# Reworked kernel tail: a third batch summed through the tensor engine, new PSUM banks for those sums, reordered last steps on the scalar, vector and tensor engines, and a split final adjacency load

A Trainium2 kernel in raw Bass, reviewed for correctness before it was run.

## The reference

~~~python
import numpy as np
import jax
import jax.numpy as jnp
def _softmax(x, axis=-1):
    return jax.nn.softmax(x, axis=axis)
def _gelu(x):
    return jax.nn.gelu(x, approximate=True)
def _silu(x):
    return jax.nn.silu(x)
def _sigmoid(x):
    return jax.nn.sigmoid(x)
def _layernorm(x, axis=-1, eps=1e-5):
    m = jnp.mean(x, axis=axis, keepdims=True)
    v = jnp.var(x, axis=axis, keepdims=True)
    return (x - m) / jnp.sqrt(v + eps)
def _scatter_add(tgt, idx, src, axis=0):
    return tgt.at[idx].add(src)
def _segment_sum(src, seg, n):
    return jax.ops.segment_sum(src, seg, n)
kernel_name = 'mk_adj_preln_d1_adj_128_10e8f1'
def setup_inputs(seed: int = 0):
    np.random.seed(seed)
    _w = jnp.asarray
    def _rec_inputs():
        import jax
        import jax.numpy as jnp
        _gk = jax.random.key(seed)
        x = -0.000929 + 1 * jax.random.normal(jax.random.fold_in(_gk, 1), (8192, 128), jnp.float32)
        _a = jax.random.bernoulli(jax.random.fold_in(_gk, 2), 0.000488281, (8192, 8192))
        adj = _a.astype(jnp.int32)
        return x, adj
    x, adj = _rec_inputs()
    def _L0_gnn_setup():
        import jax, jax.numpy as jnp
        import numpy as np
        NEG_INF = -9000000000000000.0
        ALPHA = 0.2
        key = jax.random.key(seed)
        k1, k2, k3, k4 = jax.random.split(key, 4)
        N, F_in, F_out = (8192, 128, 128)
        x = jax.random.normal(k1, (N, F_in), dtype=jnp.float32)
        adj = jax.random.randint(k2, (N, N), 0, 2, dtype=jnp.int32)
        W = jax.random.normal(k3, (F_in, F_out), dtype=jnp.float32) * (1.0 / np.sqrt(F_in))
        a = jax.random.normal(k4, (2 * F_out, 1), dtype=jnp.float32) * (1.0 / np.sqrt(2 * F_out))
        return {'x': x, 'adj': adj, 'W': W, 'a': a}
    _L0_gnn_all = _L0_gnn_setup()
    _L0_gnn_in = {k: v for k, v in _L0_gnn_all.items() if k in ('W', 'a', )}
    del _L0_gnn_all
    return {
        "x": x,
        "adj": adj,
        "L0_gnn_W": _L0_gnn_in["W"],
        "L0_gnn_a": _L0_gnn_in["a"],
    }
def reference(x, adj, L0_gnn_W, L0_gnn_a):
    import jax
    import jax.numpy as jnp
    def _L0_gnn_ref(x, adj, W, a):
        import jax, jax.numpy as jnp
        import numpy as np
        NEG_INF = -9000000000000000.0
        ALPHA = 0.2
        h = x @ W
        F_out = h.shape[1]
        a_src = a[:F_out, 0]
        a_dst = a[F_out:, 0]
        s_src = h @ a_src
        s_dst = h @ a_dst
        e = jax.nn.leaky_relu(s_src[:, None] + s_dst[None, :], negative_slope=ALPHA)
        e = jnp.where(adj > 0, e, jnp.float32(NEG_INF))
        attention = jax.nn.softmax(e, axis=1)
        h_prime = attention @ h
        return h_prime
    h = jnp.maximum(_layernorm(x, axis=-1), 0.0)
    x = x + _L0_gnn_ref(h, adj, L0_gnn_W, L0_gnn_a)
    return x
_drawn_inputs = setup_inputs
def setup_inputs(seed=0):
    import zlib
    import numpy as np
    out = dict(_drawn_inputs(seed))
    spreads = {}
    factors = {}
    for name, (base, spread) in spreads.items():
        noise = np.random.default_rng([zlib.crc32(name.encode()), seed]).standard_normal(out[name].shape)
        drawn = base * np.exp(spread * noise) if base else spread * noise
        out[name] = jnp.asarray(drawn.astype(out[name].dtype))
    for name, factor in factors.items():
        out[name] = (out[name] * factor).astype(out[name].dtype)
    return out
~~~

## The kernel before

This version passed the check below.

Parts that the change does not touch are left out, as marked.

~~~python
import concourse.bass as bass
from concourse import mybir
from contextlib import ExitStack
P = 128
N = 8192
F = 128
TILES = N // P
QUARTER = TILES // 4
STAT_GROUPS = [(0, 8), (8, 16), (16, 32), (32, 48), (48, 64)]
FOUR = 4
FOURS = TILES // FOUR
BATCH = 2
BATCHES = TILES // BATCH
EARLY_MASKS = (3, 4)
VECTOR_MASKS = {3: (2, 3), 4: (4, 5)}
FIRST_DONE = len(EARLY_MASKS) + sum(len(units) for units in VECTOR_MASKS.values())
BUFS = 4
LOGITS_LAG = 2
SUM_LAG = 3
COUNT_LAG = 1
RECORD_LAG = 2
SUMS_LAG = 4
GROUP_ENDS = (9, 19, 31)
GROUPS = len(GROUP_ENDS)
GROUP_STARTS = (0, 10, 20)
LAST = BATCHES - 1
BY_TILE = (30, 31)
SCALED = (29, 30)
SCALED_BANK = 1
WORD_BANKS = ((6, 7), (0, 4))
BIT_COLS = 512
BITS = N // BIT_COLS
PARTS = 4
UNITS = BATCH * PARTS
PART = N // PARTS
PART_BITS = BITS // PARTS
STORE_RUNS = ((0, 5), (5, 10), (10, 14), (14, 15))
SLOTS = 8
OWN = 6
SHARED = SLOTS - OWN
COLUMNS = 2 * OWN + SHARED
WIDE = 16
ROW = F + 2
S_COL, D_COL = F, F + 1
MORE = WIDE - SLOTS
REC = MORE + 4
REC_S, REC_NODE, REC_ONE = MORE, MORE + 1, MORE + 2
SUMS = F + 2
EPS = 1e-5
ALPHA = 0.2
MASKED = 9e15
EXP_BIAS = 127 * BIT_COLS
MEAN_KEY = EXP_BIAS - 1
MAGIC = 0x5F3759DF
NEWTON_STEPS = 3
SKIP = 100000.0
class Count:
    def __init__(self, sem, credit=0):
        self.sem, self.base, self.n, self.total = sem, credit, 0, credit
    def add(self, ins):
        ins.then_inc(self.sem, 1)
        self.n += 1
        return self.value()
# ... lines 64 to 72 left out
def gat_kernel(nc, x, adj, W, a, out):
    f32, bf16 = mybir.dt.float32, mybir.dt.bfloat16
    i32, u32 = mybir.dt.int32, mybir.dt.uint32
    ALU, ACT, AX = mybir.AluOpType, mybir.ActivationFunctionType, mybir.AxisListType
    table = nc.dram_tensor("table", (1 + N, ROW), f32).ap()
    mean_place, node_rows = table[0:1, :], table[1:1 + N, :]
    ctx = ExitStack()
    with ctx:
        def sb(name, shape, dt):
            return ctx.enter_context(nc.sbuf_tensor(name, shape, dt))
        def sem(name):
            return ctx.enter_context(nc.semaphore(name))
        adj_buf = sb("adj_buf", [P, UNITS, PART], i32)
        mask_buf = sb("mask_buf", [P, UNITS, PART], bf16)
        gathered = sb("gathered", [P, BUFS, BATCH * SLOTS * ROW], f32)
        g_cols = [gathered[:, buf, :].rearrange("p (k n) -> p k n", n=ROW) for buf in range(BUFS)]
# ... lines 89 to 92 left out
        normed, relu_t = [work[:, 0], work[:, 1]], [work[:, 2], work[:, 3]]
        scaled = work[:, :, :, :].rearrange("p a b f -> p (a b) f")
        e_blk, p_t = normed[0], relu_t[0]
        h_blk = x_all[:, 0:FOUR, :]
        x_row, o_row, d_diag = normed[1][:, 0, :], normed[1][:, 1, :], normed[1][:, 2, :]
        dense_adj = adj_buf[:, 0:UNITS // 2, :].rearrange("p u n -> p (u n)")
        dense_d = adj_buf[:, UNITS // 2:, :].rearrange("p u n -> p (u n)").bitcast(f32)
        dense_e = mask_buf[:, :, :].rearrange("p u n -> p (u n)").bitcast(f32)
# ... lines 101 to 156 left out
        weight = sb("weight", [P, BATCH, SLOTS], f32)
        weight_s = sb("weight_s", [P, len(SCALED), BATCH, SLOTS], f32)
        r4 = sb("r4", [P, BATCH], f32)
        w_rec = sb("w_rec", [P, REC], f32)
# ... lines 161 to 177 left out
        banks = ctx.enter_context(nc.psum_tensor("banks", [P, 8, 512], f32))
        sums_banks = (5, 1, 5)
        dve_step = sem("dve_step")
        x_loaded = [sem(f"x_loaded{k}") for k in range(len(STAT_GROUPS))]
        w_loaded, iotas, const_made = sem("w_loaded"), sem("iotas"), sem("const_made")
        w_transposed, w_copied, wa_made, w_ready = sem("w_transposed"), sem("w_copied"), sem("wa_made"), sem("w_ready")
        rstd_ready, normed_act, normed_pool, transposed = (
            sem("rstd_ready"), sem("normed_act"), sem("normed_pool"), sem("transposed"))
        relu_ready, projected, rows_ready, sd_ready = sem("relu_ready"), sem("projected"), sem("rows_ready"), sem("sd_ready")
        rows_stored = [sem(f"rows_stored{k}") for k in range(4)]
        r_summed, mean_ready, mean_taken, mean_stored = (
            sem("r_summed"), sem("mean_ready"), sem("mean_taken"), sem("mean_stored"))
        adj_loaded = [sem(f"adj_loaded{k}") for k in range(UNITS // 2)]
        mask_ready, part_packed, words_read = sem("mask_ready"), sem("part_packed"), sem("words_read")
        index_ready = sem("index_ready")
        gathers_done = [sem(f"gathers_done{k}") for k in range(BUFS)]
        end_gathers_done = [sem(f"end_gathers_done{b}") for b in range(BATCH)]
        out_stored = [sem(f"out_stored{g}") for g in range(GROUPS)]
        logits_ready, exp_ready, out_ready = sem("logits_ready"), sem("exp_ready"), sem("out_ready")
        wide_flagged, prefix_ready, one_hot_ready, records_added = (
            sem("wide_flagged"), sem("prefix_ready"), sem("one_hot_ready"), sem("records_added"))
        sums_added, sums_closed = sem("sums_added"), sem("sums_closed")
        records_closed, records_read = sem("records_closed"), sem("records_read")
        w_index_ready, w_gathers, w_logits, w_exp, w_out_ready, w_stored = (
            sem("w_index_ready"), sem("w_gathers"), sem("w_logits"), sem("w_exp"), sem("w_out_ready"), sem("w_stored"))
        weights_ready, row_scaled, row_added = sem("weights_ready"), sem("row_scaled"), sem("row_added")
        unfit_ready, unfit_summed, verdict = sem("unfit_ready"), sem("unfit_summed"), sem("verdict")
        dn_diag, dn_bcast, dn_adj, dn_x, dn_h, dn_out = (
            sem("dn_diag"), sem("dn_bcast"), sem("dn_adj"), sem("dn_x"), sem("dn_h"), sem("dn_out"))
        dn_row, dn_step, dn_sum = sem("dn_row"), sem("dn_step"), sem("dn_sum")
        keys_made, a_loaded = sem("keys_made"), sem("a_loaded")
        dn_max, dn_exp, dn_blk, dn_tr, dn_pt, dn_mm, dn_o = (
            sem("dn_max"), sem("dn_exp"), sem("dn_blk"), sem("dn_tr"), sem("dn_pt"), sem("dn_mm"), sem("dn_o"))
        def rows_of(dram, t, tiles):
            q, c = t // FOUR, t % FOUR
            return dram[q * FOUR * P:(q + 1) * FOUR * P, :].rearrange("(p c) n -> p c n", c=FOUR)[:, c:c + tiles, :]
        def tile_of(buffer, t):
            return buffer[:, bass.ds(t, 1), :].rearrange("p a f -> p (a f)")
        def group_of(i):
            return sum(1 for end in GROUP_ENDS if i > end)
        stores_in = [16 * (sum(1 for lo, _ in STORE_RUNS if group_of(lo * FOUR // BATCH) == g)
                           + (1 + BATCH if end == LAST else 0)) for g, end in enumerate(GROUP_ENDS)]
        def indexed(i, parts=BATCH):
            return i + sum(1 for j in BY_TILE if j < i) + (parts - 1 if i in BY_TILE else 0) + 1
        block = ctx.enter_context(nc.Block())
        @block.sync
        def _(sp):
            for k, (lo, hi) in enumerate(STAT_GROUPS):
                sp.dma_start(x_all[:, lo:hi, :].rearrange("p (q c) f -> p q (c f)", c=FOUR), x[lo * P:hi * P, :].rearrange("(q p c) f -> p q (c f)", p=P, c=FOUR)
                             ).then_inc(x_loaded[k], 16)
            def load_two(i, u):
                source = rows_of(adj, i * BATCH + u // PARTS, 1)[:, 0, u % PARTS * PART:(u % PARTS + 2) * PART]
                sp.dma_start(adj_buf[:, u:u + 2, :].rearrange("p u n -> p (u n)"), source).then_inc(adj_loaded[u // 2], 16)
            def load_batch(i):
                for u in range(0, UNITS, 2):
                    sp.wait_ge(mask_ready, (i - 1) * UNITS + u + 2)
                    load_two(i, u)
            def store_fours(lo, hi, group):
                sp.wait_ge(out_ready, hi * FOUR // BATCH)
                sp.dma_start(out[lo * FOUR * P:hi * FOUR * P, :].rearrange("(q p c) f -> p q (c f)", p=P, c=FOUR),
                             x_all[:, lo * FOUR:hi * FOUR, :].rearrange("p (q c) f -> p q (c f)", c=FOUR)
                             ).then_inc(out_stored[group], 16)
            def store_tiles(t, tiles, ready, group):
                sp.wait_ge(out_ready, ready)
                sp.dma_start(rows_of(out, t, tiles), x_all[:, t:t + tiles, :]).then_inc(out_stored[group], 16)
            for u in range(0, UNITS, 2):
                load_two(0, u)
            for i in range(1, BATCHES):
                load_batch(i)
            for lo, hi in STORE_RUNS:
                store_fours(lo, hi, group_of(lo * FOUR // BATCH))
            store_tiles((LAST - 1) * BATCH, BATCH, LAST, group_of(LAST))
            for b in range(BATCH):
                store_tiles(LAST * BATCH + b, 1, BATCHES + b, group_of(LAST))
            for g in range(GROUPS):
                sp.wait_ge(out_stored[g], stores_in[g])
            sp.wait_ge(w_stored, 16 * GROUPS)
            sp.wait_ge(verdict, 1)
            unfit_nodes = sp.value_load(unfit_n[0:1, 0:1], min_val=0, max_val=N)
            with sp.If(unfit_nodes > 0):
                sp.nop().then_inc(dn_out, 16)
                with sp.Fori(0, TILES) as t:
                    sp.wait_ge(dn_o, t + 1)
                    sp.dma_start(dense_adj, adj[bass.ts(t, P), :]).then_inc(dn_adj, 16)
                    sp.dma_start(x_row, x[bass.ts(t, P), :]).then_inc(dn_x, 16)
                    sp.dma_start(sd_row, node_rows[bass.ts(t, P), S_COL:ROW]).then_inc(dn_x, 16)
                    with sp.Fori(0, TILES // 4) as j:
                        sp.wait_ge(dn_mm, t * (TILES // 4) + j + 1)
                        sp.dma_start(h_blk, node_rows[bass.ts(j, 4 * P), 0:F].rearrange("(b p) f -> p b f", p=P)).then_inc(dn_h, 16)
                    sp.wait_ge(dn_o, t + 2)
                    sp.dma_start(out[bass.ts(t, P), :], o_row).then_inc(dn_out, 16)
                sp.wait_ge(dn_out, 16 * (TILES + 1))
        @block.gpsimd
        def _(pool):
# ... lines 272 to 301 left out
            def gather_batch(i):
                buf = i % BUFS
                if i >= BUFS:
                    pool.wait_ge(out_ready, i - BUFS + 1)
                if i == LAST:
                    pool.wait_ge(index_ready, indexed(i, 1))
# ... lines 308 to 311 left out
                elif i in BY_TILE:
# ... lines 313 to 315 left out
                    gather(buf, OWN, COLUMNS, gathers_done[buf])
                else:
                    pool.wait_ge(index_ready, indexed(i))
                    gather(buf, 0, COLUMNS, gathers_done[buf])
# ... lines 320 to 328 left out
            def wide_store(g):
                pool.wait_ge(out_stored[g], stores_in[g])
                pool.wait_ge(w_out_ready, g + 1)
                nc.gpsimd.indirect_dma_start(
                    out, bass.IndirectOffsetOnAxis(w_index[:, g, MORE:MORE + 1], 0), w_x[:, g, :], None,
                    bounds_check=N - 1, oob_is_err=False).then_inc(w_stored, 16)
            for i in range(BATCHES):
                gather_batch(i)
                for g in range(GROUPS - 1):
# ... lines 338 to 343 left out
        def _(act):
# ... lines 345 to 351 left out
            def normalize(g, par):
# ... lines 353 to 355 left out
                for b in (0, 1):
                    t = g * FOUR + b
                    ins = nc.scalar.activation(normed[par][:, b], tile_of(x_all, t), ACT.Identity,
                                               bias=nbias[:, bass.ds(t, 1)], scale=rstd[:, bass.ds(t, 1)])
                ins.then_inc(normed_act, 1)
            def relu_rows(g, par):
# ... lines 362 to 367 left out
                act.wait_ge(projected, g + 1)
                nc.scalar.copy(rows_all[:, bass.ds(g * FOUR, FOUR), :].rearrange("p (u w) n -> p u (w n)", u=2),
                               banks[:, 2 + 2 * par:4 + 2 * par, 0:2 * ROW]).then_inc(rows_ready, 1)
            def project(g, par, first=False, last=False):
                if not last:
                    normalize(g + 1, 1 - par)
                relu_rows(g, par)
                if not first:
                    take_rows(g - 1, 1 - par)
            def store_rows(k):
                act.wait_ge(rows_ready, (k + 1) * (FOURS // 4))
                act.dma_start(node_rows[k * QUARTER * P:(k + 1) * QUARTER * P, :].rearrange("(q p c) n -> p q (c n)", p=P, c=FOUR),
                              rows_all[:, k * QUARTER:(k + 1) * QUARTER, :].rearrange("p (q c) n -> p q (c n)", c=FOUR)
                              ).then_inc(rows_stored[k], 16)
            def mask(i, u):
                act.wait_ge(adj_loaded[u // 2], 16 * (i + 1))
                if i > 0:
                    act.wait_ge(part_packed, (i - 1) * UNITS + u + 1)
                nc.scalar.activation(mask_buf[:, u], adj_buf[:, u], ACT.Sign, bias=minus_half[:]).then_inc(mask_ready, 1)
            normalize(0, 0)
            for g in range(FOURS):
                project(g, g % 2, first=(g == 0), last=(g == FOURS - 1))
                if g in EARLY_MASKS:
                    mask(0, EARLY_MASKS.index(g))
                if g in (5, 9, 13):
                    store_rows(g // 4 - 1)
            take_rows(FOURS - 1, 1)
            store_rows(3)
            def softmax(i):
                act.wait_ge(logits_ready, i + 1)
                nc.scalar.activation(prob[:, i % 2], e2[:, i % 2], ACT.Exp).then_inc(exp_ready, 1)
# ... lines 399 to 404 left out
            act.wait_ge(mask_ready, FIRST_DONE)
            for i in range(BATCHES):
                for u in range(FIRST_DONE if i == 0 else 0, UNITS):
                    mask(i, u)
                    if u == 2 and i >= SUM_LAG:
                        softmax(i - SUM_LAG)
                    for g in range(GROUPS - 1):
                        if u == 5 and i == GROUP_ENDS[g] + 7:
                            wide_softmax(g)
                    if u == 6 and i == LAST:
                        softmax(LAST - 2)
            def scale(j):
                act.wait_ge(weights_ready, j + 1)
                for b in range(BATCH):
                    for k in range(SLOTS):
                        n = b * SLOTS + k
                        if j > 0:
                            act.wait_ge(row_added, (j - 1) * BATCH * SLOTS + n + 1)
                        nc.scalar.activation(scaled[:, n], g_view[SCALED[j] % BUFS][b][:, k, 0:F], ACT.Identity,
                                             bias=zeros[:, 0:1], scale=weight_s[:, j, b, k:k + 1]).then_inc(row_scaled, 1)
            scale(0)
            softmax(LAST - 1)
            scale(1)
            for b in range(BATCH):
                softmax_tile(LAST, b)
            wide_softmax(GROUPS - 1)
            act.wait_ge(verdict, 1)
            unfit_nodes = act.value_load(unfit_n[0:1, 0:1], min_val=0, max_val=N)
            with act.If(unfit_nodes > 0):
                act.nop().then_inc(dn_pt, 1)
                with act.Fori(0, TILES) as t:
                    act.wait_ge(dn_max, t + 1)
                    nc.scalar.activation(dense_e, dense_e, ACT.Exp, bias=cols[:, 0:1], accum_out=cols[:, 1:2]
                                         ).then_inc(dn_exp, 1)
                    act.wait_ge(dn_exp, t + 1)
                    with act.Fori(0, TILES // 4) as j:
                        act.wait_ge(dn_tr, t * (TILES // 4) + j + 1)
                        nc.scalar.copy(e_blk, dense_e[:, bass.ds(j * (4 * P), 4 * P)].rearrange("p (b f) -> p b f", b=4)
# ... lines 443 to 447 left out
        def _(dve):
# ... lines 449 to 461 left out
            dve.wait_ge(iotas, 6)
            v.tensor_scalar(ident[:], diff, 0.0, None, ALU.is_equal)
            v.tensor_scalar(before[:], diff, 0.0, None, ALU.is_gt)
            done.add(v.tensor_copy(column_1[:], column))
# ... lines 466 to 496 left out
            def masks(units):
                for u in units:
                    dve.wait_ge(adj_loaded[u // 2], 16)
                    done.add(v.tensor_scalar(mask_buf[:, u], adj_buf[:, u], 0.0, 2.0, ALU.is_gt, ALU.mult))
                dve.wait_ge(mask_ready, units[0])
# ... lines 502 to 530 left out
            def find_words(i, b):
                bank = banks[:, WORD_BANKS[i % 2][b]]
                dve.wait_ge(part_packed, i * UNITS + PARTS * (b + 1))
                done.add(v.max(words[:, b, 0:8], bank))
                settled()
                v.match_replace(rest[:, b], words[:, b, 0:8], bank, -float(1 << BITS)).then_inc(words_read, 1)
                dve.wait_ge(words_read, i * BATCH + b + 1)
                done.add(v.max(words[:, b, 8:16], rest[:, b]))
                settled()
            def decode(i, lo=0, hi=BATCH, beside=()):
                B, par = slice(lo, hi), i % BUFS
                beside = iter(beside)
# ... lines 543 to 618 left out
                settled()
                for _ in beside:
                    done.add(v.memset(fence[:], 0.0))
                    settled()
            def make_records(i):
# ... lines 624 to 637 left out
                done.add(v.tensor_tensor(unfit_all[:], unfit_all[:], unfit[:], ALU.max))
            def place_wide(i):
                par = i % BUFS
                dve.wait_ge(wide_flagged, i + 1)
                dve.wait_ge(prefix_ready, i + 1)
                v.scalar_tensor_tensor(pos[:], banks[:, 2, 0:BATCH], wide_base[:, 0:1], is_wide[:, par], ALU.add, ALU.mult)
                yield
                v.tensor_tensor(wide_base[:], wide_base[:], banks[:, 2, BATCH:BATCH + 1], ALU.add)
                v.tensor_scalar(unfit[:, 3], pos[:], float(P), None, ALU.subtract)
# ... lines 647 to 650 left out
                ins.then_inc(one_hot_ready, 1)
                yield
                if i in GROUP_ENDS:
                    v.memset(wide_base[:], 1.0)
                    yield
            def logits(i, lo=0, hi=BATCH):
                par, B, two = i % BUFS, slice(lo, hi), i % 2
                if i == LAST:
                    dve.wait_ge(end_gathers_done[0], 16 * SLOTS)
                    if hi == BATCH:
                        dve.wait_ge(end_gathers_done[1], 16 * OWN)
                else:
                    dve.wait_ge(gathers_done[par], 16 * COLUMNS * (i // BUFS + 1))
                for b in range(lo, hi):
                    v.tensor_scalar(e[:, b], g_view[par][b][:, :, D_COL], sd_all[:, i * BATCH + b, 0:1], None, ALU.add)
                yield
                v.scalar_tensor_tensor(e2[:, two, B], e[:, B], ALPHA, e[:, B], ALU.mult, ALU.max)
                yield
                v.tensor_tensor(e[:, B], e2[:, two, B], masked[:, par, B], ALU.add)
                yield
                v.tensor_reduce(max_sum[:, par, B, 0], e[:, B], AX.X, ALU.max)
                yield
                v.tensor_tensor(e2[:, two, B], e[:, B], max_sum[:, par, B, 0:1].to_broadcast([P, hi - lo, SLOTS]), ALU.subtract
                                ).then_inc(logits_ready, 1)
                yield
            def scaled_weights(j):
                i, two = SCALED[j], SCALED[j] % 2
                sums = max_sum[:, i % BUFS, :, 1]
                dve.wait_ge(exp_ready, i + 1)
                v.tensor_reduce(sums, prob[:, two], AX.X, ALU.add)
                yield
                v.reciprocal(r4[:], sums)
                yield
                v.tensor_tensor(weight_s[:, j], prob[:, two], r4[:].unsqueeze(2).to_broadcast([P, BATCH, SLOTS]), ALU.mult
                                ).then_inc(weights_ready, 1)
                yield
            def take_added(j):
                at = j * BATCH * F
                rows = x_all[:, SCALED[j] * BATCH:(SCALED[j] + 1) * BATCH, :].rearrange("p b f -> p (b f)")
                dve.wait_ge(row_added, (j + 1) * BATCH * SLOTS)
                v.tensor_tensor(rows, rows, banks[:, SCALED_BANK, at:at + BATCH * F], ALU.add).then_inc(out_ready, 1)
            def chained(one, other):
                yield from one
                yield from other
            def alone(steps):
                for _ in steps:
                    done.add(v.memset(fence[:], 0.0))
                    settled()
            def weighted_sum(i, lo=0, hi=BATCH, beside=()):
                par, B, two = i % BUFS, slice(lo, hi), i % 2
                beside = iter(beside)
                dve.wait_ge(exp_ready, i + 1 + (lo if i == LAST else 0))
                l4 = max_sum[:, par, B, 1]
                next(beside, None)
                done.add(v.tensor_reduce(l4, prob[:, two, B], AX.X, ALU.add))
                settled()
                next(beside, None)
                done.add(v.reciprocal(r4[:, B], l4))
                settled()
                next(beside, None)
                done.add(v.tensor_tensor(weight[:, B], prob[:, two, B], r4[:, B].unsqueeze(2).to_broadcast([P, hi - lo, SLOTS]), ALU.mult))
                at = [x_all[:, i * BATCH + b, :] for b in range(BATCH)]
                for k in range(SLOTS):
                    settled()
                    next(beside, None)
                    for b in range(lo, hi):
                        ins = v.scalar_tensor_tensor(at[b], g_view[par][b][:, k, 0:F], weight[:, b, k:k + 1], at[b],
                                                     ALU.mult, ALU.add)
                    if k < SLOTS - 1:
                        done.add(ins)
                ins.then_inc(out_ready, 1)
            def wide_index(g):
                dve.wait_ge(records_closed, g + 1)
# ... lines 724 to 786 left out
                        wide_sum(g)
            for i in range(LAST):
                find_words(i, 0)
                if i in BY_TILE:
                    decode(i, 0, 1)
                if i >= SUM_LAG:
                    weighted_sum(i - SUM_LAG, beside=logits(i - LOGITS_LAG))
                elif i >= LOGITS_LAG:
                    alone(logits(i - LOGITS_LAG))
                find_words(i, 1)
                decode(i, 1 if i in BY_TILE else 0, BATCH, beside=place_wide(i - COUNT_LAG) if i >= COUNT_LAG else ())
                make_records(i)
                wide_steps(i)
            find_words(LAST, 0)
            decode(LAST, 0, 1)
            weighted_sum(LAST - 3, beside=chained(logits(LAST - 2), scaled_weights(0)))
            find_words(LAST, 1)
            decode(LAST, 1, BATCH, beside=place_wide(LAST - 1))
            make_records(LAST)
            alone(logits(LAST - 1))
            alone(place_wide(LAST))
            alone(scaled_weights(1))
            done.add(v.tensor_tensor(unfit_all[:], unfit_all[:], unfit[:], ALU.max))
            settled()
            done.add(v.tensor_reduce(unfit_top[:], unfit_all[:], AX.XY, ALU.max))
            settled()
            v.tensor_scalar(unfit_top[:], unfit_top[:], 0.0, None, ALU.is_gt).then_inc(unfit_ready, 1)
            wide_index(GROUPS - 1)
            dve.wait_ge(unfit_summed, 1)
            v.tensor_copy(unfit_n[:], banks[:, 2, 8:9]).then_inc(verdict, 1)
            take_added(0)
            alone(logits(LAST, 0, 1))
            take_added(1)
            weighted_sum(LAST, 0, 1)
            alone(logits(LAST, 1, BATCH))
            weighted_sum(LAST, 1, BATCH)
            wide_logits(GROUPS - 1)
            wide_sum(GROUPS - 1)
            dve.wait_ge(verdict, 1)
            unfit_nodes = dve.value_load(unfit_n[0:1, 0:1], min_val=0, max_val=N)
            with dve.If(unfit_nodes > 0):
                dve.nop().then_inc(dn_row, 1)
                dve.nop().then_inc(dn_o, 1)
                dve.nop().then_inc(dn_step, 1)
                with dve.Fori(0, FOURS) as q:
                    for c in range(FOUR):
                        dve.wait_ge(dn_bcast, q * FOUR + (c + 1))
                        v.tensor_scalar(d_diag, ident[:], sd_all[:, q * FOUR + c, 1:2], None, ALU.mult).then_inc(dn_diag, 1)
                        dve.wait_ge(dn_bcast, q * FOUR + (c + 2))
                        v.tensor_copy(dense_d[:, bass.ds(q * (FOUR * P), FOUR * P)].rearrange("p (n c) -> p n c", c=FOUR)[:, :, c],
# ... lines 837 to 867 left out
        def _(pe):
            mm = nc.tensor.matmul
            pe.wait_ge(const_made, 1)
            pe.wait_ge(w_loaded, 16)
            nc.tensor.transpose(banks[:, 6, 0:P], w_ext[:, 0:F], ident[:]).then_inc(w_transposed, 1)
            pe.wait_ge(w_copied, 1)
            pe.wait_ge(a_loaded, 32)
            mm(banks[:, 7, 0:2], w_t, a_sb[:], start=True, stop=True).then_inc(wa_made, 1)
            pe.wait_ge(w_ready, 1)
            def transpose_rows(g, par):
# ... lines 878 to 881 left out
                for b in range(FOUR):
                    ins = nc.tensor.transpose(banks[:, par, b * P:(b + 1) * P], normed[par][:, b], ident[:])
                ins.then_inc(transposed, 1)
            def project(g, par):
# ... lines 886 to 901 left out
            pe.wait_ge(r_summed, 1)
            mm(banks[:, 0, 0:F], r_sum_cols[:], w_ext[:, 0:F], start=True, stop=True).then_inc(mean_ready, 1)
            pe.wait_ge(rows_ready, FOURS)
            pe.wait_ge(keys_made, 1)
            def pack(i, u):
                b, h = u // PARTS, u % PARTS
                bank = banks[:, WORD_BANKS[i % 2][b]]
                pe.wait_ge(mask_ready, i * UNITS + u + 1)
                if h == 0:
                    if i >= 2:
                        pe.wait_ge(words_read, (i - 2) * BATCH + b + 1)
                    if i == 1:
                        pe.wait_ge(mean_taken, 1)
                    mm(bank, ones_b[0:3, :], key_rows[0:3, :], start=True, stop=False)
                for c in range(PART_BITS):
                    ins = mm(bank, bit_ident[:, h * PART_BITS + c], mask_buf[:, u, c * BIT_COLS:(c + 1) * BIT_COLS],
                             start=False, stop=(h == PARTS - 1 and c == PART_BITS - 1))
                ins.then_inc(part_packed, 1)
            def count_wide(i):
# ... lines 921 to 924 left out
                for b in range(BATCH):
                    mm(banks[:, 2, b:b + 1], before[:], wide[:, b:b + 1], start=True, stop=(b == 0))
                    for c in range(b):
                        mm(banks[:, 2, b:b + 1], ones_b[:], wide[:, c:c + 1], start=False, stop=(c == b - 1))
                for b in range(BATCH):
                    ins = mm(banks[:, 2, BATCH:BATCH + 1], ones_b[:], wide[:, b:b + 1], start=(b == 0), stop=(b == BATCH - 1))
                ins.then_inc(prefix_ready, 1)
            def add_records(i):
# ... lines 933 to 937 left out
                for b in range(BATCH):
                    ins = mm(banks[:, 3, 0:REC], one_hot[:, i % BUFS, b], rec[:, i % BUFS, b], start=False, stop=False)
                ins.then_inc(records_added, 1)
                if i in GROUP_ENDS:
                    add_zeros(records, start=False, stop=True).then_inc(records_closed, 1)
            def add_sums(i):
                group = group_of(i)
                if i in GROUP_STARTS:
                    if sums_banks[group] in sums_banks[:group]:
                        pe.wait_ge(w_out_ready, sums_banks.index(sums_banks[group]) + 1)
                    add_zeros(sums[group], start=True, stop=False)
                pe.wait_ge(out_ready, i + 1 + (BATCH - 1 if i == LAST else 0))
                bank = sums_banks[group]
                for b in range(BATCH):
                    mm(banks[:, bank, 0:F], one_hot[:, i % BUFS, b], x_all[:, i * BATCH + b, :], start=False, stop=False)
                    ins = mm(banks[:, bank, F:SUMS], one_hot[:, i % BUFS, b], max_sum[:, i % BUFS, b], start=False, stop=False)
                ins.then_inc(sums_added, 1)
                if i in GROUP_ENDS:
                    add_zeros(sums[group], start=False, stop=True).then_inc(sums_closed, 1)
            def add_zeros(region, start, stop):
                return mm(region, ones[:], zeros[:, 0:region.shape[1]], start=start, stop=stop)
            records = banks[:, 3, 0:REC]
            sums = [banks[:, bank, 0:SUMS] for bank in sums_banks]
            for i in range(BATCHES):
                pack(i, 0)
                if i >= SUMS_LAG:
                    add_sums(i - SUMS_LAG)
                for u in (1, 2):
                    pack(i, u)
                if i >= RECORD_LAG:
                    add_records(i - RECORD_LAG)
                pack(i, 3)
                if i >= COUNT_LAG:
                    count_wide(i - COUNT_LAG)
                for u in range(4, UNITS):
                    pack(i, u)
            def add_rows(j, lo, hi):
                for n in range(lo, hi):
                    k = n % SLOTS
                    at = (j * BATCH + n // SLOTS) * F
                    pe.wait_ge(row_scaled, j * BATCH * SLOTS + n + 1)
                    mm(banks[:, SCALED_BANK, at:at + F], ident[:], scaled[:, n], start=(k == 0), stop=(k == SLOTS - 1)
                       ).then_inc(row_added, 1)
            add_sums(LAST - 3)
            add_rows(0, 0, SLOTS)
            add_records(LAST - 1)
            add_rows(0, SLOTS, BATCH * SLOTS)
            count_wide(LAST)
            add_records(LAST)
            pe.wait_ge(unfit_ready, 1)
            mm(banks[:, 2, 8:9], ones[:], unfit_top[:], start=True, stop=True).then_inc(unfit_summed, 1)
            add_sums(LAST - 2)
            add_rows(1, 0, BATCH * SLOTS)
            for i in (LAST - 1, LAST):
                add_sums(i)
            pe.wait_ge(verdict, 1)
            unfit_nodes = pe.value_load(unfit_n[0:1, 0:1], min_val=0, max_val=N)
            with pe.If(unfit_nodes > 0):
                pe.nop().then_inc(dn_bcast, 1)
                pe.nop().then_inc(dn_tr, 1)
                pe.nop().then_inc(dn_mm, 1)
                with pe.Fori(0, TILES) as j:
                    pe.wait_ge(dn_diag, j + 1)
                    pe.wait_ge(dn_row, j + 1)
                    mm(banks[:, 4, 0:P], ones[:], d_diag, start=True, stop=True).then_inc(dn_bcast, 1)
                pe.wait_ge(dn_row, TILES + 2)
                with pe.Fori(0, TILES) as t:
                    pe.wait_ge(dn_o, t + 1)
                    mm(banks[:, 5, 0:F], ones[:], d_diag, start=True, stop=False)
                    with pe.Fori(0, TILES // 4) as j:
                        at = t * (TILES // 4) + j
                        pe.wait_ge(dn_blk, at + 1)
                        pe.wait_ge(dn_pt, at + 1)
                        for b in range(4):
                            ins = nc.tensor.transpose(banks[:, 4, b * P:(b + 1) * P], e_blk[:, b], ident[:])
                        ins.then_inc(dn_tr, 1)
                        pe.wait_ge(dn_pt, at + 2)
                        pe.wait_ge(dn_h, 16 * at + 16)
                        for b in range(4):
                            ins = mm(banks[:, 5, 0:F], p_t[:, b], h_blk[:, b], start=False, stop=False)
                        ins.then_inc(dn_mm, 1)
                    mm(banks[:, 5, 0:F], ones[:], d_diag, start=False, stop=True).then_inc(dn_sum, 1)
def among_first_two(g):
    return isinstance(g, int) and g < 2
def kernel(**inputs):
    import numpy as np
    import concourse.bacc as bacc
    from concourse.bass_utils import run_bass_kernel_spmd
    nc = bacc.Bacc("TRN2", target_bir_lowering=False, num_devices=1)
    arrays, args = {}, []
    for name in ("x", "adj", "L0_gnn_W", "L0_gnn_a"):
        arrays[f"in_{name}"] = np.ascontiguousarray(inputs[name])
        args.append(nc.dram_tensor(f"in_{name}", arrays[f"in_{name}"].shape,
                                   mybir.dt.from_np(arrays[f"in_{name}"].dtype), kind="ExternalInput").ap())
    args.append(nc.dram_tensor("out", (N, F), mybir.dt.float32, kind="ExternalOutput").ap())
# ... lines 1033 to 1035 left out
~~~

## The change

The last batches lie on the critical path after the adjacency matrix has streamed in. The change moves the weighted neighbour sum of batch 28 from the vector engine to the scalar and tensor engines, as batches 29 and 30 already were. The three sums go to banks 6, 1 and 7. The final adjacency load is cut into two transfers with separate semaphores, so that the next-to-last part can be masked before the last part lands.

~~~diff
--- before.py
+++ after.py
@@ -24,10 +24,10 @@
 GROUPS = len(GROUP_ENDS)
 GROUP_STARTS = (0, 10, 20)
 LAST = BATCHES - 1
 BY_TILE = (30, 31)
-SCALED = (29, 30)
-SCALED_BANK = 1
+SCALED = (28, 29, 30)
+SCALED_AT = ((6, 0), (1, 0), (7, 0))
 WORD_BANKS = ((6, 7), (0, 4))
 BIT_COLS = 512
 BITS = N // BIT_COLS
 PARTS = 4
@@ -200,8 +200,9 @@
         records_closed, records_read = sem("records_closed"), sem("records_read")
         w_index_ready, w_gathers, w_logits, w_exp, w_out_ready, w_stored = (
             sem("w_index_ready"), sem("w_gathers"), sem("w_logits"), sem("w_exp"), sem("w_out_ready"), sem("w_stored"))
         weights_ready, row_scaled, row_added = sem("weights_ready"), sem("row_scaled"), sem("row_added")
+        last_loaded = sem("last_loaded")
         unfit_ready, unfit_summed, verdict = sem("unfit_ready"), sem("unfit_summed"), sem("verdict")
         dn_diag, dn_bcast, dn_adj, dn_x, dn_h, dn_out = (
             sem("dn_diag"), sem("dn_bcast"), sem("dn_adj"), sem("dn_x"), sem("dn_h"), sem("dn_out"))
         dn_row, dn_step, dn_sum = sem("dn_row"), sem("dn_step"), sem("dn_sum")
@@ -230,9 +231,14 @@
                 sp.dma_start(adj_buf[:, u:u + 2, :].rearrange("p u n -> p (u n)"), source).then_inc(adj_loaded[u // 2], 16)
             def load_batch(i):
                 for u in range(0, UNITS, 2):
                     sp.wait_ge(mask_ready, (i - 1) * UNITS + u + 2)
-                    load_two(i, u)
+                    if i == LAST and u == UNITS - 2:
+                        source = rows_of(adj, i * BATCH + u // PARTS, 1)[:, 0, :]
+                        sp.dma_start(adj_buf[:, u, :], source[:, N - 2 * PART:N - PART]).then_inc(adj_loaded[u // 2], 16)
+                        sp.dma_start(adj_buf[:, u + 1, :], source[:, N - PART:N]).then_inc(last_loaded, 16)
+                    else:
+                        load_two(i, u)
             def store_fours(lo, hi, group):
                 sp.wait_ge(out_ready, hi * FOUR // BATCH)
                 sp.dma_start(out[lo * FOUR * P:hi * FOUR * P, :].rearrange("(q p c) f -> p q (c f)", p=P, c=FOUR),
                              x_all[:, lo * FOUR:hi * FOUR, :].rearrange("p (q c) f -> p q (c f)", c=FOUR)
@@ -379,9 +385,12 @@
                 act.dma_start(node_rows[k * QUARTER * P:(k + 1) * QUARTER * P, :].rearrange("(q p c) n -> p q (c n)", p=P, c=FOUR),
                               rows_all[:, k * QUARTER:(k + 1) * QUARTER, :].rearrange("p (q c) n -> p q (c n)", c=FOUR)
                               ).then_inc(rows_stored[k], 16)
             def mask(i, u):
-                act.wait_ge(adj_loaded[u // 2], 16 * (i + 1))
+                if i == LAST and u == UNITS - 1:
+                    act.wait_ge(last_loaded, 16)
+                else:
+                    act.wait_ge(adj_loaded[u // 2], 16 * (i + 1))
                 if i > 0:
                     act.wait_ge(part_packed, (i - 1) * UNITS + u + 1)
                 nc.scalar.activation(mask_buf[:, u], adj_buf[:, u], ACT.Sign, bias=minus_half[:]).then_inc(mask_ready, 1)
             normalize(0, 0)
@@ -422,10 +431,11 @@
                             act.wait_ge(row_added, (j - 1) * BATCH * SLOTS + n + 1)
                         nc.scalar.activation(scaled[:, n], g_view[SCALED[j] % BUFS][b][:, k, 0:F], ACT.Identity,
                                              bias=zeros[:, 0:1], scale=weight_s[:, j, b, k:k + 1]).then_inc(row_scaled, 1)
             scale(0)
+            scale(1)
             softmax(LAST - 1)
-            scale(1)
+            scale(2)
             for b in range(BATCH):
                 softmax_tile(LAST, b)
             wide_softmax(GROUPS - 1)
             act.wait_ge(verdict, 1)
@@ -684,15 +694,12 @@
                 v.tensor_tensor(weight_s[:, j], prob[:, two], r4[:].unsqueeze(2).to_broadcast([P, BATCH, SLOTS]), ALU.mult
                                 ).then_inc(weights_ready, 1)
                 yield
             def take_added(j):
-                at = j * BATCH * F
+                bank, left = SCALED_AT[j]
                 rows = x_all[:, SCALED[j] * BATCH:(SCALED[j] + 1) * BATCH, :].rearrange("p b f -> p (b f)")
                 dve.wait_ge(row_added, (j + 1) * BATCH * SLOTS)
-                v.tensor_tensor(rows, rows, banks[:, SCALED_BANK, at:at + BATCH * F], ALU.add).then_inc(out_ready, 1)
-            def chained(one, other):
-                yield from one
-                yield from other
+                v.tensor_tensor(rows, rows, banks[:, bank, left:left + BATCH * F], ALU.add).then_inc(out_ready, 1)
             def alone(steps):
                 for _ in steps:
                     done.add(v.memset(fence[:], 0.0))
                     settled()
@@ -798,15 +805,18 @@
                 make_records(i)
                 wide_steps(i)
             find_words(LAST, 0)
             decode(LAST, 0, 1)
-            weighted_sum(LAST - 3, beside=chained(logits(LAST - 2), scaled_weights(0)))
+            alone(scaled_weights(0))
+            alone(logits(LAST - 2))
+            alone(scaled_weights(1))
+            alone(place_wide(LAST - 1))
             find_words(LAST, 1)
-            decode(LAST, 1, BATCH, beside=place_wide(LAST - 1))
+            decode(LAST, 1, BATCH)
             make_records(LAST)
             alone(logits(LAST - 1))
             alone(place_wide(LAST))
-            alone(scaled_weights(1))
+            alone(scaled_weights(2))
             done.add(v.tensor_tensor(unfit_all[:], unfit_all[:], unfit[:], ALU.max))
             settled()
             done.add(v.tensor_reduce(unfit_top[:], unfit_all[:], AX.XY, ALU.max))
             settled()
@@ -814,10 +824,11 @@
             wide_index(GROUPS - 1)
             dve.wait_ge(unfit_summed, 1)
             v.tensor_copy(unfit_n[:], banks[:, 2, 8:9]).then_inc(verdict, 1)
             take_added(0)
+            take_added(1)
             alone(logits(LAST, 0, 1))
-            take_added(1)
+            take_added(2)
             weighted_sum(LAST, 0, 1)
             alone(logits(LAST, 1, BATCH))
             weighted_sum(LAST, 1, BATCH)
             wide_logits(GROUPS - 1)
@@ -971,25 +982,26 @@
                     count_wide(i - COUNT_LAG)
                 for u in range(4, UNITS):
                     pack(i, u)
             def add_rows(j, lo, hi):
+                bank, left = SCALED_AT[j]
                 for n in range(lo, hi):
-                    k = n % SLOTS
-                    at = (j * BATCH + n // SLOTS) * F
+                    k, at = n % SLOTS, left + n // SLOTS * F
                     pe.wait_ge(row_scaled, j * BATCH * SLOTS + n + 1)
-                    mm(banks[:, SCALED_BANK, at:at + F], ident[:], scaled[:, n], start=(k == 0), stop=(k == SLOTS - 1)
+                    mm(banks[:, bank, at:at + F], ident[:], scaled[:, n], start=(k == 0), stop=(k == SLOTS - 1)
                        ).then_inc(row_added, 1)
-            add_sums(LAST - 3)
+            pe.wait_ge(words_read, LAST * BATCH)
             add_rows(0, 0, SLOTS)
             add_records(LAST - 1)
             add_rows(0, SLOTS, BATCH * SLOTS)
             count_wide(LAST)
             add_records(LAST)
             pe.wait_ge(unfit_ready, 1)
             mm(banks[:, 2, 8:9], ones[:], unfit_top[:], start=True, stop=True).then_inc(unfit_summed, 1)
-            add_sums(LAST - 2)
             add_rows(1, 0, BATCH * SLOTS)
-            for i in (LAST - 1, LAST):
+            add_sums(LAST - 3)
+            add_rows(2, 0, BATCH * SLOTS)
+            for i in range(LAST - 2, BATCHES):
                 add_sums(i)
             pe.wait_ge(verdict, 1)
             unfit_nodes = pe.value_load(unfit_n[0:1, 0:1], min_val=0, max_val=N)
             with pe.If(unfit_nodes > 0):
~~~

## The check

The check is the build for the chip, then a run in the instruction-level simulator with its race detector on. The run must end, and the outputs must be finite and agree with the reference within bounds. The ways it can end:

A. it passes
B. a data race: two accesses to the same memory (SBUF, PSUM or DRAM) that nothing orders, a PSUM bank conflict among them
C. a semaphore race: a wait that different increments can meet, or an increment or clear that is not ordered with a wait and can change what the wait sees
D. deadlock or hang: instructions wait on each other for ever, whether the build finds the cycle, the simulator stops, or the run times out
E. NaN or inf turns up in an output or on the way
F. wrong values: finite, but they differ from the reference by more than the check allows
G. a read of memory that was never written or still holds another tile's data, or an access out of bounds
H. the build refuses the kernel: no space, an operand or instruction that the hardware rules do not allow, or a check of the builder such as low-precision accumulation
I. the chip stops the program with an error

## The review, before the run

**PSUM banks (highest risk).** `SCALED_AT = ((6, 0), (1, 0), (7, 0))` reuses the word banks of batch 30, since `WORD_BANKS[0]` is (6, 7).
- Their last readers are `find_words(30, 0)` and `find_words(30, 1)`. The final bank read there is `match_replace`, which raises `words_read` to 61 and 62. The new `pe.wait_ge(words_read, LAST * BATCH)` waits for exactly 62.
- Batch 31 packs into banks 0 and 4, so nothing else writes 6 or 7.
- Bank 1 held the group 1 sums. Their DVE reader precedes `weights_ready`, which leads through `row_scaled` to PE, as before.
- Each bank holds two 128-column groups, opened and closed one after the other. The second `start=True` clears written bits of a finished group only, so no partial sum is lost.
- `take_added` reads after `row_added` 16, 32 and 48. PE does not write that bank again, so there is no bank conflict.

**Count of `out_ready`.** The main loop ends with `weighted_sum(27)`, giving 28. The three `take_added` calls give 29, 30 and 31, and the two halves of batch 31 give 32 and 33.
- `add_sums(28)` waits for 29 and `add_sums(31)` for 33.
- `store_fours(14, 15)` waits for 30, `store_tiles` for 31, 32 and 33, and `gather_batch(31)` for 28. All match batch order.

**Deadlock over the tail.**
- DVE `scaled_weights(0)` needs `exp_ready` 29, which is `softmax(28)` after `mask(31, 2)`.
- `logits(29)` then lets ACT run `softmax(29)` after `mask(31, 6)`. `scaled_weights(1)` needs that, and it precedes `mask(31, 7)`, so nothing there depends on `find_words(LAST, 1)`.
- `place_wide(30)` needs `prefix_ready` 31. PE raises it in `count_wide(30)`, before `pack(31, 4)`.
- `scale(1)` needs `row_added` 1 to 16, all from `add_rows(0, ...)`. Between its halves PE runs only `add_records(30)`, whose one-hot is made by then.
- `softmax(30)` follows, then `scaled_weights(2)`, `unfit_ready`, `unfit_summed` and `take_added(0)`.
- PE then passes `add_rows(1)`, `add_sums(28)` on 29 and `add_rows(2)`. ACT's `scale(2)` waits for `row_added` 17 to 32. No cycle remains.

**Reused SBUF buffers.**
- `scaled` has 16 slots. The wait `(j - 1) * BATCH * SLOTS + n + 1` covers j = 1 and j = 2.
- `weight_s` has `len(SCALED)` = 3 planes, costing 64 more bytes per partition.
- `prob[:, 0]`: `softmax(30)` waits for `logits_ready` 31, after `scaled_weights(0)` has read it. `prob[:, 1]`: batch 31's tiles wait for 32, after `scaled_weights(1)`.
- `e2` planes are rewritten only after DVE has seen the `exp_ready` of the softmax that read them.
- `gathered` buffers 0 to 2 have no later batch. Batch 31 uses buffer 3, freed at 28.
- `one_hot` and `max_sum` plane 0 stay intact until the delayed `add_sums(28)`, since no batch 32 exists.

**Same-engine DVE order.** Each moved generator runs under `alone`, which puts a fenced memset after each step. `place_wide(30)` writes `unfit[:, 3]` before `make_records(LAST)` folds it in.

**Final load.** For u = 6 the slices are 4096:6144 and 6144:8192 of tile 63, equal to the old range. `adj_loaded[3]` still reaches 16·32 for `mask(31, 6)`. `last_loaded` receives 16 from one DMA, which `mask(31, 7)` alone awaits. Both transfers follow `mask_ready` 248, so units 6 and 7 have been read.

**Numerics and uninitialised reads.** Batch 28 takes the path batches 29 and 30 already took, in fp32 with identity matmuls. It reads the same gathered columns that `weighted_sum` read.

**Build.** One semaphore makes about 88 of the 256 on the core, of which some are reserved. `chained` and `SCALED_BANK` are gone, and no visible line still uses them.

**Least trust.** The reuse of banks 6 and 7 and the moved `place_wide(LAST - 1)` deserve the least, since parts of `place_wide`, `decode` and `count_wide` are not shown. The old PE order already forces `prefix_ready` 31 before `find_words(LAST, 1)`, which closes that suspicion.

A 90%, B 3%, C 1%, D 2%, E 0.5%, F 1.5%, G 0.5%, H 1%, I 0.5%.

Forecast: A.

## The result

The version passed the check.

## An earlier try

An earlier version of this change failed with a data race:

~~~text
PsumBankConflict: PSUM bank conflict (core 0): DVE READ(banks) and the earlier PE WRITE(banks) both use PSUM bank 1, partitions 0-31, and nothing orders them: the earlier instruction is PE instruction #1609 and engine DVE is only synchronized with PE instructions through #1599. Two engines may not access one 2048-byte PSUM bank within the same 32-partition quadrant at the same time, reads included and whether or not their bytes overlap (here partitions 0-127 on PE and 0-127 on DVE): the bank is one single-ported RAM per partition and the hardware does not arbitrate. On trn2 the NEFF runs to completion and NRT reports TRAINIUM_NC_ERROR_TYPE_PSUM_COLLISION (NRT_EXEC_COMPLETED_WITH_ERR, code 1004), a colliding read can return corrupted data and a colliding Activation or DVE write is mostly dropped; measured for every pairing of a PE write, an Activation read or write and a DVE read or write in one block, clean across quadrants and across banks. Order the two with a semaphore wait, or put them on different banks. (neuron-cc's scheduler fences such pairs, in a pass concourse does not run; Tile serializes the accesses to each PSUM bank.)
[cut]
~~~

From that version to this one:

~~~diff
--- before.py
+++ after.py
@@ -20,19 +20,19 @@
 COUNT_LAG = 1
 RECORD_LAG = 2
 SUMS_LAG = 4
 GROUP_ENDS = (9, 19, 31)
 GROUPS = len(GROUP_ENDS)
 GROUP_STARTS = (0, 10, 20)
 LAST = BATCHES - 1
 BY_TILE = (30, 31)
 SCALED = (28, 29, 30)
-SCALED_AT = ((6, 0), (1, 0), (1, 2 * 128))
+SCALED_AT = ((6, 0), (1, 0), (7, 0))
 WORD_BANKS = ((6, 7), (0, 4))
 BIT_COLS = 512
 BITS = N // BIT_COLS
 PARTS = 4
 UNITS = BATCH * PARTS
 PART = N // PARTS
 PART_BITS = BITS // PARTS
 STORE_RUNS = ((0, 5), (5, 10), (10, 14), (14, 15))
 SLOTS = 8
~~~

## Which parts matter

Each of these was run through the same check:

- the change without its part at lines 383 to 427 (from `act.wait_ge(adj_loaded[u // 2], 16 * (i + 1))`) of the kernel before: failed with a data race ("RaceCondition: Single-core race (core 0) / READ(adj_buf) without proper synchronization with prior op WRITE(adj_buf) that updates last_loaded to 16, but this READ only waited on last_loaded >= 0. The prior op is SDMA packets on HWDGE queue of SP (qSPDynamicHW) engines 0,1,2,3,4,5,6,7,8,9,10,11,12,13,14,15 (#133 on engine 0). / Prior Instruction I-309 :  SP DMACopy out=[dt.int32@adj_buf_set+14336:[[16384, 128], [1, 2048]]] in=[dt.int32@in_adj_set+62945280:[[32768, 128], [1, 2048]]] queue=qSPDynamicHW mode=Copy oob_is_err=True cce_op=AluOpType.bypass singl")

## Why

**Three sums in three banks.** `SCALED_AT = ((6, 0), (1, 0), (7, 0))` is the constant that decides this version. `take_added(1)` reads bank 1 after `row_added` 32, and PE can by then be entering `add_rows(2, 0, BATCH * SLOTS)`.

The only wait on DVE output in between is in `add_sums(LAST - 3)`, which asks for `out_ready` 28 + 1 = 29. `take_added(0)` raises the count to 29; `take_added(1)` raises it to 30. PE may therefore start the third sum while DVE reads the second. With bank 7 the two touch different banks.

The earlier try put the third sum at `(1, 2 * 128)`, beside the second. It failed with "DVE READ(banks) and the earlier PE WRITE(banks) both use PSUM bank 1". Disjoint columns did not help, because the bank is the unit. The single printed difference is this constant. DVE uses of bank 1 outside `take_added`, such as reading the group 1 sums, are common to both versions, and this one passes.

The kernel before could share one bank because its PE ran `add_sums(LAST - 2)`, waiting for `out_ready` 30, ahead of the second sum. At that point 30 came from `take_added(0)`, the read that had to be finished. Moving the sums took that order away.

**Banks 6 and 7 taken from the packed words.** Batch 30 packs there. `find_words` reads each bank for the last time in `match_replace`, which raises `words_read` to 61 and 62. `pe.wait_ge(words_read, LAST * BATCH)` waits for 62, and batch 31 packs into banks 0 and 4. The same order also follows from `find_words(30, 1)` to `scaled_weights(0)`, `weights_ready`, `row_scaled` and PE. Whether the kernel passes without the explicit wait is not run.

**The split load.** The last part now raises `last_loaded`, and `mask(31, 7)` waits for 16 on it. `adj_loaded[3]` still reaches 32 × 16 = 512, which `mask(31, 6)` needs. Without the ACT edits (lines 383 to 427) the check reported a race on `adj_buf` in which the read "only waited on last_loaded >= 0". The destination offset, 14336 = 7 × 2048, is unit 7. The source offset, 62945280, is row 15 × 512 + 3, column 6144, as the slice intends.

That variant also restored the old order of `scale` calls and left out `scale(2)`. The load race came first, so the run says nothing about that order.

**Order of the PE tail.** `out_ready` 29 now comes from `take_added(0)`, which needs `row_added` 16 and follows the wait for `unfit_summed`. PE issues `add_rows(0, ...)` and the `unfit_summed` matmul before `add_sums(LAST - 3)`. Had `add_sums(LAST - 3)` stayed at the head of the tail, PE would wait there for 29 while the matmuls that lead to 29 stood behind it. That deadlock is not run.

**Reused SBUF.** `scaled` holds 16 rows. `scale(j)` waits for `(j - 1) * BATCH * SLOTS + n + 1`, so each row is consumed before it is overwritten. `one_hot` and `max_sum` plane 0 survive until the late `add_sums(28)`, since batch 32 does not exist.

**Not settled.** No run isolates the moved `place_wide(LAST - 1)`, the ACT order or the third pass over the rows of `scaled`. Nothing shown says whether the `unfit_nodes > 0` branch was executed.

## On a chip

The PSUM page of the Trainium skill says that the chip neither arbitrates nor stalls on a bank collision but raises an error, with wrong data possible, so the separation of banks matters there too. A simulator pass leaves open whether the reordered tail is faster on a chip; nothing shown measures that.

## The review in hindsight

The forecast was right. The deciding step was "PE does not write that bank again, so there is no bank conflict", applied after `take_added` had been matched with `row_added` 16, 32 and 48. That is the property the earlier try lacked, since its third sum wrote bank 1 after `row_added` 32.

The split load was also closed correctly: "`last_loaded` receives 16 from one DMA, which `mask(31, 7)` alone awaits". The run without the ACT edits shows that this wait is needed.

One shortfall is in emphasis. The review placed least trust in the reuse of banks 6 and 7 and in the moved `place_wide`. It did not say that the second sum must differ in bank from both others: PE does not wait for `take_added(0)` before the second sum, and the wait between the second and third sums covers only `take_added(0)`. For the third sum, comparing `out_ready` 29 in `add_sums(LAST - 3)` with the 30 raised by `take_added(1)` would have shown it. The conclusion does not change.

## What to carry to other kernels

When work is inserted into a chain that shares a PSUM bank, find the wait that ordered the old reader before the next writer, and recount which instruction now raises it to that value. A wait can survive a reorder and protect a different read. Disjoint columns of one bank do not keep a matmul and a vector read apart; the order, the bank or the 32-partition quadrant must. When a transfer is split and one half gets its own semaphore, every reader of that half must be ordered after that half's completion.
